# A change to a kernel

A Trainium2 kernel in Tile for eight cores. Each change is traced through the code before it is run; then its result is given, and at the end why.

## The inputs

From the reference program:

~~~python
kernel_name = 'mk_xattn_ffn_d1_seqx_r4_f18d63'
~~~

The reference program's inputs, by name, type and shape, before any split over the cores:

~~~text
x: bfloat16 [32, 112, 256]
ctx_1024: bfloat16 [32, 375, 256]
L0_xattn_ln_l_w: bfloat16 [256]
L0_xattn_ln_l_b: bfloat16 [256]
L0_xattn_ln_c_w: bfloat16 [256]
L0_xattn_ln_c_b: bfloat16 [256]
L0_xattn_Wq: bfloat16 [256, 1024]
L0_xattn_Wkv: bfloat16 [256, 2048]
L0_xattn_Wo: bfloat16 [1024, 256]
L0_xattn_bo: bfloat16 [256]
L0_ffn_w1_w: bfloat16 [1024, 256]
L0_ffn_w1_s: bfloat16 [1024]
L0_ffn_w2_w: bfloat16 [1024, 256]
L0_ffn_w2_s: bfloat16 [1024]
L0_ffn_h1_w: bfloat16 [1024, 1024]
L0_ffn_h1_s: bfloat16 [1024]
L0_ffn_h2_w: bfloat16 [1024, 1024]
L0_ffn_h2_s: bfloat16 [1024]
L0_ffn_w3_w: bfloat16 [256, 1024]
L0_ffn_w3_s: bfloat16 [256]
~~~

## The kernel

This version passes the check below.

~~~python
import concourse.bass as bass
import concourse.tile as tile
from concourse import mybir
from concourse.masks import make_identity
BF = mybir.dt.bfloat16
F32 = mybir.dt.float32
ACT = mybir.ActivationFunctionType
ALU = mybir.AluOpType
PSUM = bass.MemoryType.PSUM
NB = 4
N = 112
S = 375
SP_ = 125
D = 256
H = 16
DH = 64
INNER = 1024
HID = 1024
EPS = 1e-5
CLIP = 11.0
NWARM = 44
GROUPS = [list(range(8))]
ORDER = (
    15, 27, 32, 37, 57, 22, 42, 46, 61, 71, 52, 77, 67, 92, 0, 82, 115, 7, 87, 122,
    13, 95, 105, 101, 135, 112, 125, 141, 132, 145, 460, 490, 466, 470, 496, 167, 476, 157, 151, 1020,
    172, 162, 510, 177, 540, 1052, 516, 183, 1027, 480, 520, 1032, 530, 547, 526, 188, 537, 550, 1037, 487,
    1041, 1057, 560, 1046, 1078, 192, 262, 1100, 201, 2514, 207, 257, 566, 590, 1107, 453, 580, 1132, 596, 1112,
    196, 448, 587, 2519, 556, 443, 1062, 1137, 570, 1066, 267, 1143, 500, 252, 1118, 576, 458, 272, 506, 2572,
    214, 278, 1071, 1180, 2567, 1121, 1082, 1126, 1187, 283, 1089, 1146, 2582, 288, 1151, 1157, 2577, 301, 228, 2524,
    1162, 296, 362, 293, 347, 240, 1192, 218, 352, 230, 1198, 357, 246, 223, 2529, 367, 1201, 1090, 1212, 373,
    1206, 1217, 600, 236, 1097, 1260, 606, 1222, 2587, 1238, 2534, 1226, 640, 2592, 1231, 630, 378, 1292, 646, 1297,
    610, 636, 1267, 309, 1303, 381, 660, 2603, 617, 670, 620, 397, 676, 1242, 650, 1169, 386, 627, 666, 657,
    391, 1272, 2613, 680, 1249, 2607, 700, 311, 710, 317, 706, 687, 690, 2539, 1340, 717, 323, 696, 1170, 1372,
    1278, 740, 2598, 1377, 1281, 790, 1177, 1250, 746, 2544, 1286, 797, 325, 1306, 1257, 760, 1383, 331, 1317, 810,
    1347, 335, 1352, 2618, 816, 2549, 800, 2622, 766, 1420, 1311, 1357, 807, 341, 780, 1322, 730, 786, 1427, 2628,
    750, 1361, 1329, 1432, 720, 1366, 757, 770, 1386, 1397, 1452, 1391, 404, 1457, 1438, 2637, 2643, 1500, 1441, 1402,
    1446, 2632, 1409, 776, 1532, 736, 1537, 726, 1478, 1330, 1507, 406, 2554, 412, 820, 1543, 1512, 1463, 850, 417,
    1466, 840, 1517, 1337, 826, 1580, 1471, 857, 2304, 1410, 1521, 1587, 420, 846, 1482, 880, 1557, 426, 1592, 1489,
    900, 887, 906, 1598, 2648, 1417, 1526, 1612, 1546, 2559, 950, 1617, 2305, 956, 2652, 1551, 1622, 920, 1601, 2312,
    1490, 2564, 1562, 926, 1638, 430, 2317, 1606, 2322, 940, 1497, 436, 890, 2328, 947, 1660, 896, 2662, 1569, 1626,
    910, 2333, 1692, 830, 916, 1697, 2338, 860, 1631, 1667, 870, 836, 1703, 1672, 2698, 2340, 930, 1642, 2346, 1678,
    2682, 1740, 2693, 1649, 867, 1681, 2703, 937, 1686, 2730, 1772, 1706, 2673, 1777, 1711, 1747, 2736, 1783, 2678, 1722,
    876, 2747, 2668, 2705, 1752, 1717, 1758, 1570, 1729, 2658, 1761, 1650, 2711, 1577, 1766, 2715, 2722, 1786, 1657, 1820,
    1798, 1791, 2727, 2350, 1827, 2740, 2688, 2356, 1832, 1730, 2752, 960, 980, 1837, 1802, 1841, 1737, 2360, 1809, 966,
    1877, 1852, 1846, 970, 2367, 986, 2755, 2372, 2377, 2760, 1857, 2383, 2765, 977, 1900, 2388, 2770, 1863, 1932, 1810,
    1866, 2392, 1000, 2777, 1871, 2395, 1817, 2780, 2401, 1006, 1882, 2785, 1937, 1889, 2830, 1907, 1943, 2790, 1912, 2836,
    2805, 1918, 2847, 2840, 1921, 2795, 2852, 1926, 1980, 1958, 1946, 2012, 1951, 2017, 2801, 1962, 2811, 2023, 2815, 1987,
    1969, 1992, 1890, 2822, 2060, 1997, 2827, 2001, 990, 2067, 2006, 2855, 2038, 2072, 996, 2880, 2092, 2026, 2885, 2077,
    2097, 2031, 2860, 1897, 2103, 2865, 2081, 2042, 2870, 2086, 2117, 2049, 1970, 2106, 2877, 2890, 2111, 1977, 2895, 2122,
    2140, 2409, 2901, 1010, 2906, 2172, 2147, 2129, 2152, 2050, 2177, 2157, 1017, 2220, 2057, 2410, 2252, 2227, 2130, 2182,
    2257, 2161, 3000, 2232, 2166, 2975, 2262, 2417, 2186, 2238, 3005, 2198, 2422, 2191, 2427, 2137, 2910, 2241, 2980, 2202,
    2246, 2985, 2277, 2433, 2209, 2266, 2935, 2438, 2271, 2990, 2443, 2915, 2996, 2282, 2920, 2289, 2925, 3010, 2931, 3015,
    2940, 3021, 2945, 3026, 2950, 2445, 2210, 2956, 2452, 2290, 2961, 2217, 3040, 2297, 3030, 3046, 3057, 2455, 3037, 3050,
    2461, 3065, 3062, 3075, 3071, 2465, 3082, 3087, 2965, 2472, 2477, 2482, 3090, 2972, 2488, 3095, 3100, 2493, 3105, 3115,
    2497, 3111, 3120, 2500, 3125, 2507, 3130, 3363, 3368, 3200, 3388, 3136, 3225, 3206, 3394, 3165, 3231, 3217, 3170, 3242,
    3175, 3374, 3396, 3140, 3145, 3210, 3404, 3376, 3235, 3222, 3180, 3247, 3150, 3384, 3186, 3155, 3275, 3161, 3280, 3285,
    3290, 3250, 3296, 3255, 3260, 3265, 3190, 3271, 3300, 3197, 3305, 3408, 3310, 3414, 3325, 3330, 3335, 3340, 3416, 3315,
    3346, 3424, 3321, 3350, 3357, 3428, 3448, 3434, 3454, 3436, 3456, 3444, 3464,
)
def input_shard_spec():
    b = (("core_a", "core_b", "hbm"), None, None)
    return {"x": b, "ctx_1024": b}
class Res:
    def __init__(self, cap):
        self.cap, self.allocs = cap, []
class Tok:
    def __init__(self, res):
        self.res, self.users, self.left, self.end, self.idx, self.tile = res, 0, 0, 0, None, None
class Step:
    def __init__(self, engs, fn, prio, deps, acq, use, lat, ready):
        self.engs, self.fn, self.prio, self.deps = engs, fn, prio, deps
        self.acq, self.use, self.lat, self.ready = acq, use, lat, ready
        self.end = None
class Sched:
    ENGINES = ("PE", "ACT", "DVE", "POOL", "SP")
    def __init__(self):
        self.steps = []
    def add(self, engs, fn, prio, deps=(), acq=(), use=(), lat=None, ready=0):
        s = Step(engs, fn, prio, [d for d in deps if d is not None], list(acq), list(use), lat, ready)
        for t in set(s.acq + s.use):
            t.users += 1
            t.left += 1
        self.steps.append(s)
        return s
    def run(self):
        assert sorted(o // 5 for o in ORDER) == list(range(len(self.steps)))
        for o in ORDER:
            s, e = self.steps[o // 5], self.ENGINES[o % 5]
            assert e in s.engs
            for k in s.acq:
                k.idx = len(k.res.allocs) % k.res.cap
                k.res.allocs.append(k)
            s.fn(e)
PR = {
    "ln": -120, "tr": -1510, "q": -780, "k": -3250, "v": 4040, "v2": 7980,
    "qk": 6380, "mx": -410, "clip": 1540, "pv": -2870, "xb": 5700, "w": -1000,
    "ch0": -1170, "ch1": -10110, "ch2": -2290, "ch3": -880, "sc": 5680, "f1": -1200,
    "f1e": -4470, "h1": 2920, "h1e": 3690, "exc": 6729, "h2": 19380, "h2e": -6990,
}
def mmc(cols):
    return 0.5128 * cols
def kernel(tc, ins, outs):
    nc = tc.nc
    x, ctx = ins["x"], ins["ctx_1024"]
    Wq, Wkv, Wo = ins["L0_xattn_Wq"], ins["L0_xattn_Wkv"], ins["L0_xattn_Wo"]
    out = outs[0]
    V, A, G, P = nc.vector, nc.scalar, nc.gpsimd, nc.tensor
    with (
        tc.tile_pool(name="const", bufs=1) as cp,
        tc.tile_pool(name="ps_proj", bufs=4, space=PSUM) as pproj,
        tc.tile_pool(name="ps_s", bufs=2, space=PSUM) as pss,
    ):
        def bufs(n, shape, dt, name):
            return [cp.tile(shape, dt, name=f"{name}{i}") for i in range(n)]
        ctx_sb = bufs(NB, [SP_, 3, D], BF, "ctx")
        x_sb = cp.tile([N, NB, D], BF, name="x_sb")
        wq = cp.tile([128, 2, INNER], BF, name="wq")
        wkv = cp.tile([128, 2, 2 * INNER], BF, name="wkv")
        wo = cp.tile([128, 8, D], BF, name="wo")
        vec_sb = cp.tile([8, 128], BF, name="vec_sb")
        s_bc = bufs(4, [128, HID], BF, "s_bc")
        bo_bc = cp.tile([N, D], BF, name="bo_bc")
        s3_bc = cp.tile([128, D], BF, name="s3_bc")
        ident = cp.tile([128, 128], BF, name="ident")
        nhalf = cp.tile([128, 4], F32, name="nhalf")
        vec = cp.tile([128, 8], F32, name="vec")
        NPB = 4
        vaug = bufs(2, [128, 3, H, DH + 1], BF, "vaug")
        pbuf = bufs(NPB, [N, 4, 384], BF, "pbuf")
        ptb = bufs(NPB, [128, 12 * N + 16], BF, "ptb")
        w1T = cp.tile([128, 2, HID], BF, name="w1T")
        w2T = cp.tile([128, 2, HID], BF, name="w2T")
        h1T = cp.tile([128, 8, HID], BF, name="h1T")
        h2T = cp.tile([128, 8, HID], BF, name="h2T")
        w3T = cp.tile([128, 8, D], BF, name="w3T")
        cz = bufs(2, [128, 4, D], BF, "cz")
        cT = bufs(2, [128, 2, S], BF, "cT")
        kT = bufs(2, [128, 8, S], BF, "kT")
        qT = cp.tile([128, 8, NB, 128], BF, name="qT")
        xb = cp.tile([N, NB, D], F32, name="xb")
        x1 = cp.tile([N, NB, D], F32, name="x1")
        zT = cp.tile([128, 2, NB, N], BF, name="zT")
        NSC = 5
        scl = bufs(NSC, [N, 2, S + 1], F32, "scl")
        mx = bufs(NSC, [N, 2], F32, "mx")
        bias = bufs(NSC, [N, 2], F32, "bias")
        osb = bufs(2, [N, INNER], BF, "osb")
        oT = bufs(2, [128, 8, N], BF, "oT")
        rcs = bufs(2, [N, 4], F32, "rc")
        wk_v = Wkv[:, :].rearrange("(k p) o -> p k o", p=128)
        wq_v = Wq[:, :].rearrange("(k p) o -> p k o", p=128)
        HI = INNER // 2
        def load_ctx(b):
            nc.sync.dma_start(out=ctx_sb[b][:], in_=ctx[b].rearrange("(p j) d -> p j d", j=3))
        load_ctx(0)
        A.dma_start(out=x_sb[:, 0:1, :], in_=x[0:1, :, :].rearrange("b n d -> n b d"))
        rows = {}
        r = 0
        for nm in ["L0_xattn_ln_c_w", "L0_xattn_ln_c_b", "L0_xattn_ln_l_w", "L0_xattn_ln_l_b"]:
            A.dma_start(out=vec_sb[r:r + 2, :], in_=ins[nm][:].rearrange("(r p) -> r p", p=128))
            rows[nm] = r
            r += 2
        nc.sync.dma_start(out=wkv[:, :, 0:HI], in_=wk_v[:, :, 0:HI])
        nc.sync.dma_start(out=wq[:, :, 0:HI], in_=wq_v[:, :, 0:HI])
        nc.sync.dma_start(out=wkv[:, :, HI:INNER], in_=wk_v[:, :, HI:INNER])
        nc.sync.dma_start(out=wq[:, :, HI:], in_=wq_v[:, :, HI:])
        nc.sync.dma_start(out=wkv[:, :, INNER:INNER + HI], in_=wk_v[:, :, INNER:INNER + HI])
        load_ctx(1)
        nc.sync.dma_start(out=x_sb[:, 1:, :], in_=x[1:, :, :].rearrange("b n d -> n b d"))
        nc.sync.dma_start(out=wkv[:, :, INNER + HI:], in_=wk_v[:, :, INNER + HI:])
        load_ctx(2)
        load_ctx(3)
        nc.sync.dma_start(out=bo_bc[:], in_=ins["L0_xattn_bo"][:].unsqueeze(0).to_broadcast([N, D]))
        nc.sync.dma_start(out=wo[:], in_=Wo[:, :].rearrange("(j p) o -> p j o", p=128))
        for k, nm in enumerate(["L0_ffn_w1_s", "L0_ffn_w2_s", "L0_ffn_h1_s", "L0_ffn_h2_s"]):
            nc.sync.dma_start(out=s_bc[k][:], in_=ins[nm][:].unsqueeze(0).to_broadcast([128, HID]))
        nc.sync.dma_start(out=s3_bc[:], in_=ins["L0_ffn_w3_s"][:].unsqueeze(0).to_broadcast([128, D]))
        def col(nm, k):
            return vec[:, rows[nm] + k:rows[nm] + k + 1]
        make_identity(nc, ident[:])
        G.memset(nhalf[:], -0.5)
        sc = Sched()
        R_pj, R_sps = Res(4), Res(2)
        def alloc(tok, pool, shape, dt, name):
            tok.tile = pool.tile(shape, dt, name=name)
            return tok.tile
        def pj(tok, dt=F32):
            return alloc(tok, pproj, [128, 512 if dt == F32 else 1024], dt, "pj")
        def copy(e, o, i):
            A.copy(o, i) if e == "ACT" else V.tensor_copy(o, i)
        nln = [0]
        etab = cp.tile([128, 1], F32, name="etab")
        G.memset(etab[:], 0.0)
        def layernorm(parts, deps, prio, hold=None, act=False):
            i = nln[0]
            nln[0] += 1
            nt = sum(len(p[0]) for p in parts)
            rws = max(p[2] for p in parts)
            st = cp.tile([128, nt, 6], F32, name=f"st{i}")
            mv = cp.tile([128, nt, 2], F32, name=f"mv{i}")
            ve = cp.tile([128, nt], F32, name=f"ve{i}")
            rs = cp.tile([128, nt], F32, name=f"rs{i}")
            nm = cp.tile([128, nt], F32, name=f"nm{i}")
            if len(parts) > 1:
                G.memset(ve[:], 1.0)
                G.memset(mv[:], 0.0)
            idx, s1, j0 = [], [], 0
            for src, dst, r, mul, add, engs, ready, tok in parts:
                for j in range(len(src)):
                    s1.append(sc.add({"DVE": 335}, lambda e, j=j, j0=j0, src=src, r=r: V.bn_stats(st[:r, j0 + j, :], src[j]), prio, deps, ready=ready))
                idx.append(j0)
                j0 += len(src)
            def aggr(e):
                for p, j0 in zip(parts, idx):
                    for j in range(len(p[0])):
                        V.bn_aggr(mv[:p[2], j0 + j, :], st[:p[2], j0 + j, :])
            def root(e):
                for p, j0 in zip(parts, idx):
                    r, n = p[2], len(p[0])
                    G.tensor_scalar(ve[:r, j0:j0 + n], mv[:r, j0:j0 + n, 1], p[3], p[4], ALU.mult, ALU.add)
                G.tensor_tensor(rs[:rws, :], ve[:rws, :], nhalf[:rws, :nt], ALU.pow)
            def aggr1(e, p=None, j0=0):
                r, n = p[2], len(p[0])
                for j in range(n):
                    V.bn_aggr(mv[:r, j0 + j, :], st[:r, j0 + j, :])
                V.tensor_scalar(ve[:r, j0:j0 + n], mv[:r, j0:j0 + n, 1], p[3], p[4], ALU.mult, ALU.add)
            def sqrt(e, r, n, j0):
                A.activation(ve[:r, j0:j0 + n], ve[:r, j0:j0 + n], ACT.Sqrt)
            def recip(e, r, n, j0):
                V.reciprocal(rs[:r, j0:j0 + n], ve[:r, j0:j0 + n])
            need_nm = [set(p[5]) != {"DVE"} for p in parts]
            def negm(e):
                G.tensor_scalar(nm[:rws, :], mv[:rws, :, 0], -1.0, None, ALU.mult)
                G.tensor_tensor(nm[:rws, :], nm[:rws, :], rs[:rws, :], ALU.mult)
            if act:
                s3, prev = [], None
                for n, (p, j0) in enumerate(zip(parts, idx)):
                    r, w = p[2], len(p[0])
                    pr = prio - 50 + 25 * n
                    a = sc.add({"DVE": 75 * w + 70}, lambda e, p=p, j0=j0: aggr1(e, p, j0), pr, s1[j0:j0 + w])
                    prev = sc.add({"ACT": 200}, lambda e, r=r, w=w, j0=j0: sqrt(e, r, w, j0), pr, [a, prev], ready=1400)
                    s3.append(sc.add({"DVE": 75}, lambda e, r=r, w=w, j0=j0: recip(e, r, w, j0), pr, [prev]))
                sc.add({"ACT": 1500}, lambda e: A.activation(etab[:], etab[:], ACT.Exp), prio - 4000, [prev])
            else:
                s2 = sc.add({"DVE": 75 * nt + 60}, aggr, prio, s1)
                s3 = sc.add({"POOL": 750 + 80 * nt + 153 * len(parts)}, root, prio, [s2])
                sn = sc.add({"POOL": 330}, negm, prio, [s3]) if any(need_nm) else s3
            out_steps = []
            for (src, dst, r, mul, add, engs, ready, tok), j0, need in zip(parts, idx, need_nm):
                n = len(src)
                s4 = s3[len(out_steps)] if act else sn if need else s3
                res = []
                more = []
                if hold and out_steps:
                    more = [out_steps[0][0]]
                for j in range(n):
                    def ap(e, j=j, c=j0 + j, src=src, dst=dst, r=r):
                        if e == "DVE":
                            V.tensor_scalar(dst(j), src[j], mv[:r, c, 0:1], rs[:r, c:c + 1], ALU.subtract, ALU.mult)
                        elif e == "ACT":
                            A.activation(dst(j), src[j], ACT.Identity, scale=rs[:r, c:c + 1], bias=nm[:r, c:c + 1])
                        else:
                            G.tensor_scalar(dst(j), src[j], rs[:r, c:c + 1], nm[:r, c:c + 1], ALU.mult, ALU.add)
                    res.append(sc.add(dict(engs), ap, prio, [s4] + more + (res[:1] if tok else []), acq=[tok] if tok and j == 0 else (),
                                      use={t for t in (tok, hold) if t}))
                out_steps.append(res)
            return out_steps
        def vec_t(dst, src, n):
            tok = Tok(R_pj)
            a = sc.add({"PE": 60}, lambda e: P.transpose(pj(tok, BF)[:, 0:n], src[:], ident[0:n, 0:n]), -900 if n == 8 else 900,
                       ready=5000 if n == 8 else 14000, acq=[tok])
            return sc.add({"DVE": 80}, lambda e: V.tensor_copy(dst[:], tok.tile[:, 0:n]), -900 if n == 8 else 900, [a], use=[tok])
        s_vec = vec_t(vec, vec_sb, 8)
        def memsets(e):
            G.memset(qT[:, :, :, N:].rearrange("p m b n -> p (m b) n"), 0.0)
            for t in vaug:
                G.memset(t[:, :, :, DH:DH + 1], 1.0)
            for t in pbuf:
                G.memset(t[:, :, S:384], 0.0)
            for t in ptb:
                G.memset(t[:, 12 * N:], 0.0)
        s_mem = sc.add({"POOL": 1500}, memsets, -500, ready=6500)
        t_warm = Tok(R_pj)
        def warm(e):
            w = pj(t_warm)[:, 0:128]
            for _ in range(NWARM):
                P.matmul(w, lhsT=ident[:], rhs=ident[:], start=True, stop=True)
        sc.add({"PE": 4500}, warm, -3000, ready=1200, acq=[t_warm])
        R_cz, R_cT, R_kT, R_va = Res(2), Res(2), Res(2), Res(2)
        t_cT = [Tok(R_cT) for _ in range(NB)]
        t_kT = [Tok(R_kT) for _ in range(NB)]
        t_va = [Tok(R_va) for _ in range(NB)]
        ctx_ready = [2700, 9500, 12000, 13000]
        x_ready = [3200, 10000, 10000, 10000]
        czT = bufs(2, [128, 8, 128], BF, "czT")
        lTb = bufs(2, [128, 2, N], BF, "lT")
        R_lT, R_czT = Res(2), Res(2)
        for t in cz:
            G.memset(t[96:, :, :], 0.0)
        s_cT, s_q = [], {}
        for b in range(NB):
            pr, prt = (b * 800 + PR["ln"], b * 800 + PR["tr"]) if b else (-1000, -750)
            t_lT, t_cz, t_czT = Tok(R_lT), Tok(R_cz), Tok(R_czT)
            pc = ([ctx_sb[b][:, j, :] for j in range(3)], lambda j, t=t_cz: cz[t.idx][:SP_, j, :], SP_, 1.0, EPS,
                  {"POOL": 550, "DVE": 256, "ACT": 490} if b else {"DVE": 256}, ctx_ready[b], t_cz)
            px = ([x_sb[:, b, :]], lambda j, t=t_cz: cz[t.idx][:N, 3, :], N, 1.0 + EPS, EPS * EPS,
                  {"POOL": 550, "DVE": 256, "ACT": 490} if b else {"DVE": 256}, x_ready[b], None)
            ap, apx = layernorm([pc, px], ap[:1] if b else (), pr, t_cz, act=b == 0)
            wc = [(col("L0_xattn_ln_c_w", k), col("L0_xattn_ln_c_b", k)) for k in range(2)]
            wl = [(col("L0_xattn_ln_l_w", k), col("L0_xattn_ln_l_b", k)) for k in range(2)]
            def affine(e, o, i, w):
                if e == "ACT":
                    A.activation(o, i, ACT.Identity, scale=w[0], bias=w[1])
                else:
                    (V if e == "DVE" else G).tensor_scalar(o, i, w[0], w[1], ALU.mult, ALU.add)
            ev = []
            if b:
                def xbar(e, t=t_cz, u=t_czT):
                    nc.sync.dma_start_transpose(out=czT[u.idx][:], in_=cz[t.idx][:].rearrange("p j d -> p (j d)"))
                xb_ = sc.add({"SP": 1220}, xbar, prt, ap + apx + ([xb_] if b > 1 else []), acq=[t_czT, t_cT[b]], use=[t_cz], lat=1900)
            for k in range(2):
                tok = Tok(R_pj)
                def tr(e, k=k, tok=tok, t=t_cz):
                    tp = pj(tok, BF)
                    for j in range(3):
                        P.transpose(tp[:, j * 126:j * 126 + SP_], cz[t.idx][:SP_, j, k * 128:(k + 1) * 128], ident[0:SP_, 0:SP_])
                def evac(e, b=b, k=k, tok=tok, u=t_czT, w=wc[k]):
                    if b:
                        i = czT[u.idx][:, 0:6, :].rearrange("p (j k) s -> p j k s", k=2)[:, :, k, 0:SP_]
                    else:
                        i = tok.tile[:, 0:378].rearrange("p (j s) -> p j s", j=3)[:, :, 0:SP_]
                    affine(e, cT[t_cT[b].idx][:, k, :].rearrange("p (j s) -> p j s", j=3), i, w)
                if b:
                    a, us, en = xb_, t_czT, {"POOL": 830, "DVE": 385, "ACT": 600}
                else:
                    a, us, en = sc.add({"PE": 200}, tr, prt, ap, acq=[tok] + ([] if k else [t_cT[b]]), use=[t_cz]), tok, {"DVE": 381, "ACT": 550}
                s_tr0 = s_tr0 if k else a
                ev.append(sc.add(en, evac, prt, [a, s_tr0, s_vec], use=[us, t_cT[b]]))
            s_cT.append(ev)
            tok = Tok(R_pj)
            def trx(e, tok=tok, t=t_cz):
                tp = pj(tok, BF)
                for k in range(2):
                    P.transpose(tp[:, k * N:(k + 1) * N], cz[t.idx][:N, 3, k * 128:(k + 1) * 128], ident[0:N, 0:N])
            def evx(e, b=b, tok=tok, t=t_lT, u=t_czT, wl=wl):
                for k in range(2):
                    i = czT[u.idx][:, 6 + k, 0:N] if b else tok.tile[:, k * N:(k + 1) * N]
                    affine(e, lTb[t.idx][:, k, :], i, wl[k])
            if b:
                a, us, en = xb_, t_czT, {"POOL": 600, "DVE": 330}
            else:
                a, us, en = sc.add({"PE": 130}, trx, prt, apx, acq=[tok], use=[t_cz]), tok, {"DVE": 480, "ACT": 660}
            s_lT = sc.add(en, evx, prt, [a, s_vec], acq=[t_lT], use=[us, t_lT])
            for m0, nm in (((0, 2), (2, 2), (4, 4)) if b == 0 else ((0, 4), (4, 4))):
                tok = Tok(R_pj)
                def mm(e, b=b, m0=m0, nm=nm, tok=tok, t=t_lT):
                    ps = pj(tok)
                    for m in range(nm):
                        for k in range(2):
                            P.matmul(ps[:, m * N:(m + 1) * N], lhsT=wq[:, k, (m0 + m) * 128:(m0 + m + 1) * 128], rhs=lTb[t.idx][:, k, :], start=(k == 0), stop=(k == 1))
                def evac(e, b=b, m0=m0, nm=nm, tok=tok):
                    o, i = qT[:, m0:m0 + nm, b, 0:N], tok.tile[:, 0:nm * N].rearrange("p (m n) -> p m n", n=N)
                    if e == "DVE":
                        V.tensor_scalar(o, i, DH ** -0.5, None, ALU.mult)
                    else:
                        A.mul(o, i, DH ** -0.5)
                pq = (8 * b + m0) * 100 + PR["q"]
                a = sc.add({"PE": 115 * nm}, mm, pq, [s_lT], acq=[tok], use=[t_lT], ready=6000 if m0 < 4 else 7500)
                sq = sc.add({"DVE": nm * 117 + 65, "ACT": nm * 93 + 51}, evac, pq, [a], use=[tok])
                for m in range(m0, m0 + nm):
                    s_q[b, m] = sq
        def xb_prep(j):
            return lambda e: G.tensor_tensor(xb[:, j, :], x_sb[:, j, :], bo_bc[:], ALU.add)
        s_xb = [sc.add({"POOL": 700}, xb_prep(j), PR["xb"], ready=16000) for j in range(NB)]
        vrows = [128, 128, S - 256]
        s_k, s_v = {}, {}
        for b in range(NB):
            for m in range(8):
                tok = Tok(R_pj)
                def mm(e, b=b, m=m, tok=tok):
                    ps = pj(tok)
                    for k in range(2):
                        P.matmul(ps[:, 0:S], lhsT=wkv[:, k, m * 128:(m + 1) * 128], rhs=cT[t_cT[b].idx][:, k, :], start=(k == 0), stop=(k == 1))
                def evac(e, b=b, m=m, tok=tok):
                    copy(e, kT[t_kT[b].idx][:, m, :], tok.tile[:, 0:S])
                pr = (8 * b + m) * 100 + PR["k"]
                a = sc.add({"PE": 385}, mm, pr, s_cT[b] + ([k0] if m else []), acq=[tok] + ([] if m else [t_kT[b]]),
                           use=[t_cT[b]], ready=5200 if m < 4 else 7000)
                k0 = k0 if m else a
                s_k[b, m] = sc.add({"ACT": 363, "DVE": 455}, evac, pr, [a], use=[tok, t_kT[b]])
            for hf in range(2):
                for c in range(3):
                    tok = Tok(R_pj)
                    def mm(e, b=b, c=c, hf=hf, tok=tok):
                        ps, r = pj(tok), vrows[c]
                        for k in range(2):
                            P.matmul(ps[:r, :], lhsT=cT[t_cT[b].idx][:, k, c * 128:c * 128 + r],
                                     rhs=wkv[:, k, INNER + hf * 512:INNER + (hf + 1) * 512], start=(k == 0), stop=(k == 1))
                    def evac(e, b=b, c=c, hf=hf, tok=tok):
                        r = vrows[c]
                        copy(e, vaug[t_va[b].idx][:r, c, hf * 8:(hf + 1) * 8, 0:DH], tok.tile[:r, :].rearrange("p (h d) -> p h d", d=DH))
                    pr = 800 * b + PR["v2" if hf else "v"]
                    first = hf == 0 and c == 0
                    a = sc.add({"PE": 527}, mm, pr, s_cT[b] + ([] if first else [v0]), acq=[tok] + ([t_va[b]] if first else []),
                               use=[t_cT[b]], ready=11000)
                    v0 = a if first else v0
                    s_v[b, hf, c] = sc.add({"ACT": 478, "DVE": 597}, evac, pr, [a, s_mem], use=[tok, t_va[b]])
        NS = 8 * NB
        R_scl, R_pb, R_pt, R_os, R_oT = Res(NSC), Res(NPB), Res(NPB), Res(2), Res(2)
        t_sps = [Tok(R_sps) for _ in range(NS)]
        t_scl = [Tok(R_scl) for _ in range(NS)]
        t_pb = [Tok(R_pb) for _ in range(NS // 2)]
        t_pt = [Tok(R_pt) for _ in range(NS // 2)]
        t_os = [Tok(R_os) for _ in range(NB)]
        t_oT = [Tok(R_oT) for _ in range(NB)]
        s_exp, s_exp0, s_tp, s_pv, s_qk = {}, {}, {}, {}, {}
        for i in range(NS):
            b, m = divmod(i, 8)
            g = i // 2
            pr = i * 100
            def qk(e, i=i, b=b):
                for n in (i, i + 1):
                    m, t = n % 8, alloc(t_sps[n], pss, [128, 2, 512], F32, "sps")
                    for hh in range(2):
                        P.matmul(t[:, hh, 0:S], lhsT=qT[hh * 64:(hh + 1) * 64, m, b, :], rhs=kT[t_kT[b].idx][hh * 64:(hh + 1) * 64, m, :], start=True, stop=True)
            def rowmax(hh, i=i):
                def f(e):
                    n = t_scl[i].idx
                    V.tensor_scalar(scl[n][:, hh, 0:S], t_sps[i].tile[:N, hh, 0:S], -CLIP, None, ALU.max, ALU.max, accum_out=mx[n][:, hh:hh + 1])
                return f
            def mkbias(e, i=i):
                n = t_scl[i].idx
                (V if e == "DVE" else G).tensor_scalar(bias[n][:], mx[n][:], CLIP, -1.0, ALU.min, ALU.mult)
            def exps(hh, i=i, g=g):
                def f(e):
                    n = t_scl[i].idx
                    A.activation(pbuf[t_pb[g].idx][:, (i % 2) * 2 + hh, 0:S], scl[n][:, hh, 0:S], ACT.Exp, bias=bias[n][:, hh:hh + 1])
                return f
            def clip(h0, h1, g=g):
                def f(e):
                    p = pbuf[t_pb[g].idx][:, h0:h1, 0:S]
                    (V if e == "DVE" else G).tensor_scalar(p, p, 1.0, None, ALU.min)
                return f
            if i % 2 == 0:
                s_qk[i] = s_qk[i + 1] = sc.add({"PE": 610}, qk, pr + PR["qk"], [s_mem, s_k[b, m], s_q[b, m], s_k[b, m + 1], s_q[b, m + 1], s_qk.get(i - 1)],
                                               acq=[t_sps[i], t_sps[i + 1]], use=[t_kT[b]])
            a = s_qk[i]
            r0 = sc.add({"DVE": 455}, rowmax(0), pr + PR["mx"], [a], acq=[t_scl[i]], use=[t_sps[i]])
            r1 = sc.add({"DVE": 455}, rowmax(1), pr + PR["mx"], [a, r0], use=[t_sps[i], t_scl[i]])
            bi = sc.add({"POOL": 180, "DVE": 72}, mkbias, pr + PR["mx"] + 10, [r1], use=[t_scl[i]])
            e0 = sc.add({"ACT": 499}, exps(0), pr, [bi, s_exp.get(i - 1), s_mem], acq=[t_pb[g]] if i % 2 == 0 else [], use=[t_scl[i], t_pb[g]])
            s_exp0[i] = e0
            s_exp[i] = e1 = sc.add({"ACT": 499}, exps(1), pr, [bi, e0], use=[t_scl[i], t_pb[g]])
            if i % 2 == 0:
                continue
            c0 = sc.add({"POOL": 1310, "DVE": 167}, clip(0, 1), pr - 100, [s_exp0[i - 1]], use=[t_pb[g]])
            cl = sc.add({"DVE": 362}, clip(1, 4), pr + PR["clip"], [e1, s_exp[i - 1]], use=[t_pb[g]])
            def ptr(e, g=g):
                nc.sync.dma_start_transpose(out=ptb[t_pt[g].idx][:, 0:12 * N].rearrange("p (c n) -> p c n", n=N),
                                            in_=pbuf[t_pb[g].idx][:].rearrange("p h s -> p (h s)"))
            s_tp[g] = sc.add({"SP": 1500}, ptr, pr + 60, [cl, c0, s_tp.get(g - 1)], acq=[t_pt[g]], use=[t_pb[g]], lat=1900)
            gg = g % 4
            tok, t_rc = Tok(R_pj), None
            def pv(e, b=b, g=g, gg=gg, tok=tok):
                PT, va = ptb[t_pt[g].idx], vaug[t_va[b].idx]
                ops = pj(tok)[:, 0:4 * (DH + 1)].rearrange("p (h d) -> p h d", d=DH + 1)
                for hh in range(4):
                    for c in range(3):
                        r = vrows[c]
                        o0 = (hh * 3 + c) * N
                        P.matmul(ops[:, hh, :], lhsT=PT[:r, o0:o0 + 128], rhs=va[:r, c, gg * 4 + hh, :], start=(c == 0), stop=(c == 2))
            def pvev(e, b=b, g=g, gg=gg, tok=tok):
                ops, rc = tok.tile[:, 0:4 * (DH + 1)].rearrange("p (h d) -> p h d", d=DH + 1), rcs[g % 2]
                V.reciprocal(rc[:], ops[:N, :, DH])
                V.tensor_tensor(
                    osb[t_os[b].idx][:, gg * 256:(gg + 1) * 256].rearrange("p (h d) -> p h d", d=DH),
                    ops[:N, :, 0:DH], rc[:].unsqueeze(2).to_broadcast([N, 4, DH]), ALU.mult)
            a = sc.add({"PE": 400}, pv, pr + PR["pv"], [s_tp[g]] + [s_v[b, gg // 2, c] for c in range(3)], acq=[tok], use=[t_pt[g], t_va[b]])
            s_pv[g] = sc.add({"DVE": 460}, pvev, pr + PR["pv"] + 10, [a, s_pv.get(g - 1)], acq=[t_os[b]] if gg == 0 else [], use=[tok, t_os[b]])
        R_fz = Res(2)
        fz = bufs(2, [N, D], BF, "fz")
        s_zT, s_x1 = {}, {}
        for b in range(NB):
            rush = b in (1, NB - 1)
            pr = PR[f"ch{b}"]
            if not rush:
                def otr(e, b=b):
                    nc.sync.dma_start_transpose(out=oT[t_oT[b].idx][:], in_=osb[t_os[b].idx][:])
                so = sc.add({"SP": 1100}, otr, pr, [s_pv[4 * b + gg] for gg in range(4)], acq=[t_oT[b]], use=[t_os[b]], lat=1900)
            else:
                tok = Tok(R_pj)
                def otr(e, b=b, tok=tok):
                    tp = pj(tok, BF)
                    for j in range(8):
                        P.transpose(tp[:, j * N:(j + 1) * N], osb[t_os[b].idx][:, j * 128:(j + 1) * 128], ident[0:N, 0:N])
                def otev(e, b=b, tok=tok):
                    copy(e, oT[t_oT[b].idx][:].rearrange("p j n -> p (j n)"), tok.tile[:, 0:8 * N])
                a = sc.add({"PE": 520}, otr, pr, [s_pv[4 * b + gg] for gg in range(4)], acq=[tok], use=[t_os[b]])
                so = sc.add({"DVE": 530, "ACT": 800}, otev, pr, [a], acq=[t_oT[b]], use=[tok])
            tok = Tok(R_pj)
            def womm(e, b=b, tok=tok):
                ps = pj(tok)
                for j in range(8):
                    P.matmul(ps[:N, 0:D], lhsT=oT[t_oT[b].idx][:, j, :], rhs=wo[:, j, :], start=(j == 0), stop=(j == 7))
            def woev(e, b=b, tok=tok):
                V.tensor_tensor(x1[:, b, :], tok.tile[:N, 0:D], xb[:, b, :], ALU.add)
            a = sc.add({"PE": 1050}, womm, pr, [so], acq=[tok], use=[t_oT[b]])
            s_x1[b] = sc.add({"DVE": 331}, woev, pr, [a, s_xb[b]], use=[tok])
            t_fz = Tok(R_fz)
            (ap,) = layernorm([([x1[:, b, :]], lambda j, t=t_fz: fz[t.idx][:], N, 1.0, EPS,
                                {"DVE": 330, "ACT": 490} if rush else {"POOL": 550, "ACT": 490}, 0, t_fz)], [s_x1[b]], pr)
            tok = Tok(R_pj)
            def ztr(e, t=t_fz, tok=tok):
                tp = pj(tok, BF)
                for k in range(2):
                    P.transpose(tp[:, k * N:(k + 1) * N], fz[t.idx][:, k * 128:(k + 1) * 128], ident[0:N, 0:N])
            def zev(e, b=b, tok=tok):
                copy(e, zT[:, :, b, :], tok.tile[:, 0:2 * N].rearrange("p (k n) -> p k n", k=2))
            a = sc.add({"PE": 130}, ztr, pr, ap, acq=[tok], use=[t_fz])
            s_zT[b] = sc.add({"DVE": 190, "ACT": 240}, zev, pr, [a], use=[tok])
        s_w = {}
        wpieces = [("w1", w1T[:], ins["L0_ffn_w1_w"][:, :]), ("w2", w2T[:], ins["L0_ffn_w2_w"][:, :])]
        for key, t, nm in (("h1", h1T, "L0_ffn_h1_w"), ("h2", h2T, "L0_ffn_h2_w")):
            for q in range(4):
                wpieces.append((f"{key}{q}", t[:, :, q * 256:(q + 1) * 256], ins[nm][q * 256:(q + 1) * 256, :]))
        wpieces.insert(10, ("w3", w3T[:], ins["L0_ffn_w3_w"][:, :]))
        prev = None
        for n, (key, o, i) in enumerate(wpieces):
            prev = s_w[key] = sc.add({"SP": 2115}, lambda e, o=o, i=i: nc.sync.dma_start_transpose(out=o, in_=i), n * 200 + PR["w"],
                                     [prev], lat=1900, ready=15000)
        def scaled(view, s_, deps, prio):
            def f(e):
                (V if e == "DVE" else G).tensor_tensor(view, view, s_, ALU.mult)
            return sc.add({"POOL": 2100, "DVE": 600}, f, prio, deps)
        s_sc = {}
        for n, (key, t) in enumerate((("w1", w1T), ("w2", w2T))):
            s_sc[key] = [scaled(t[:, k, :], s_bc[n][:], [s_w[key]], PR["sc"] + n) for k in range(2)]
        for n, (key, t) in enumerate((("h1", h1T), ("h2", h2T))):
            for q in range(4):
                c = slice(q * 256, (q + 1) * 256)
                s_sc[f"{key}{q}"] = [scaled(t[:, 4 * h:4 * h + 4, c], s_bc[2 + n][:, c].unsqueeze(1).to_broadcast([128, 4, 256]),
                                            [s_w[f"{key}{q}"]], PR["sc"] + 200 + 800 * n + q * 100) for h in range(2)]
        def fold(k):
            return lambda e: (V if e == "DVE" else G).tensor_tensor(w3T[:, k, :], w3T[:, k, :], s3_bc[:], ALU.mult)
        s_fold = [sc.add({"POOL": 550, "DVE": 200}, fold(k), 5000, [s_w["w3"]]) for k in range(8)]
        R_sil = Res(2)
        sil = bufs(2, [128, 4 * N], F32, "sil")
        hbuf = bufs(4, [128, 8, 2 * N], BF, "hbuf")
        raw = bufs(2, [128, 8, N], F32, "raw")
        y = cp.tile([N, NB, D], BF, name="y")
        done = s_exp[NS - 1]
        s_y, s_raw1, h1_out = {}, [], {}
        UC = 448 / 1.2 + 51
        UV = 510 / .96
        excursion = []
        def ffn(b, early, prf, peh, w3p):
            hb = 2 * (b // 2)
            hs = slice((b % 2) * N, (b % 2) * N + N)
            hA, hB = hbuf[hb][:, :, hs], hbuf[hb + 1][:, :, hs]
            hC = hA
            s_a = []
            for u in range(2):
                ta, tb, ts = Tok(R_pj), Tok(R_pj), Tok(R_sil)
                def mm(tok, w, u=u):
                    def f(e):
                        ps = pj(tok)
                        for m in range(4):
                            c = (4 * u + m) * 128
                            for k in range(2):
                                P.matmul(ps[:, m * N:(m + 1) * N], lhsT=w[:, k, c:c + 128], rhs=zT[:, k, b, :], start=(k == 0), stop=(k == 1))
                    return f
                def th(e, ta=ta, ts=ts):
                    A.activation(sil[ts.idx][:], ta.tile[:, 0:4 * N], ACT.Tanh, scale=0.5)
                def gate(e, ta=ta, ts=ts):
                    V.scalar_tensor_tensor(sil[ts.idx][:], sil[ts.idx][:], 1.0, ta.tile[:, 0:4 * N], ALU.add, ALU.mult)
                def gate2(e, tb=tb, ts=ts, u=u):
                    V.scalar_tensor_tensor(hA[:, 4 * u:4 * u + 4, :], tb.tile[:, 0:4 * N].rearrange("p (m n) -> p m n", n=N), 0.5,
                                           sil[ts.idx][:].rearrange("p (m n) -> p m n", n=N), ALU.mult, ALU.mult)
                p1, p2 = prf[0] + 40 * u, peh[0] + 40 * u
                a1 = sc.add({"PE": 8 * mmc(N)}, mm(ta, w1T), p1, [s_zT[b]] + s_sc["w1"], acq=[ta])
                t1 = sc.add({"ACT": UC}, th, p2, [a1], acq=[ts], use=[ta])
                b1 = sc.add({"PE": 8 * mmc(N)}, mm(tb, w2T), p1 + 5, [s_zT[b], a1] + s_sc["w2"], acq=[tb])
                t2 = sc.add({"DVE": UV}, gate, p2, [t1], use=[ta, ts])
                s_a.append(sc.add({"DVE": UV}, gate2, p2, [t2, b1], use=[tb, ts]))
            src, s_src = hA, s_a
            for li, (w, key, dst) in enumerate(((h1T, "h1", hB), (h2T, "h2", hC))):
                s_n = []
                for u in range(2):
                    tok = Tok(R_pj)
                    def mm(m, tok=tok, w=w, src=src, u=u):
                        def f(e):
                            ps = tok.tile if m else pj(tok)
                            c = (4 * u + m) * 128
                            for k in range(8):
                                P.matmul(ps[:, m * N:(m + 1) * N], lhsT=w[:, k, c:c + 128], rhs=src[:, k, :], start=(k == 0), stop=(k == 7))
                        return f
                    def evac(e, tok=tok, u=u, dst=dst, b=b):
                        i = tok.tile[:, 0:4 * N].rearrange("p (m n) -> p m n", n=N)
                        if early:
                            copy(e, raw[b][:, 4 * u:4 * u + 4, :], i)
                        else:
                            A.activation(dst[:, 4 * u:4 * u + 4, :], i, ACT.Gelu)
                    p1, p2 = prf[1 + li] + 40 * u, peh[1 + li] + 40 * u
                    a = None
                    for m in range(4):
                        a = sc.add({"PE": 8 * mmc(N)}, mm(m), p1, s_src + s_sc[f"{key}{2 * u + m // 2}"] + [a] + ([] if early else [done]),
                                   acq=[] if m else [tok], use=[tok])
                    s_n.append(sc.add({"ACT": UC, "DVE": UV} if early else {"ACT": UC}, evac, p2, [a] + ([] if early else [done]), use=[tok]))
                if early:
                    def gelu2(e, b=b, dst=dst):
                        A.activation(dst[:], raw[b][:], ACT.Gelu)
                    if li == 0:
                        excursion.append((gelu2, s_n))
                        yield
                        s_n = [excursion[-1]]
                    else:
                        s_n = [sc.add({"ACT": 840}, gelu2, p2, s_n + [done])]
                src, s_src = dst, s_n
            tok = Tok(R_pj)
            def mm3(e, tok=tok):
                ps = pj(tok)
                for k in range(8):
                    P.matmul(ps[:N, 0:D], lhsT=hC[:, k, :], rhs=w3T[:, k, :], start=(k == 0), stop=(k == 7))
            def yev(e, tok=tok):
                V.tensor_tensor(y[:, b, :], tok.tile[:N, 0:D], x1[:, b, :], ALU.add)
            a = sc.add({"PE": 1050}, mm3, w3p, s_src + s_fold, acq=[tok])
            s_y[b] = sc.add({"DVE": 331}, yev, w3p, [a, s_x1[b]], use=[tok])
            yield
        fe = [ffn(b, True, [PR[k] + 20 * b for k in ("f1", "h1", "h2")], [PR[k] + 20 * b for k in ("f1e", "h1e", "h2e")], 6350 + b) for b in range(2)]
        for g in fe:
            next(g)
        gel = [g for g, _ in excursion]
        excursion.append(sc.add({"ACT": 2566 + 1680}, lambda e: [g(e) for g in gel], PR["exc"], [d for _, ds in excursion for d in ds]))
        for g in fe:
            next(g)
        for b, base, w3p in ((2, 6200, 6650), (3, 6400, 6700)):
            p = [base + 100 * i for i in range(3)]
            next(ffn(b, False, p, p, w3p))
        host = [kT[0], kT[1], vaug[0], vaug[1]]
        flat = ["p m s -> p (m s)", "p m s -> p (m s)", "p c h d -> p (c h d)", "p c h d -> p (c h d)"]
        ev = [t[:].rearrange(f)[0:N, 0:8 * D].rearrange("p (r f) -> p r f", r=8) for t, f in zip(host, flat)]
        pieces = [(0, 0, N), (1, 0, N), (2, 0, N), (3, 0, 64), (3, 64, N)]
        box = {}
        def opening(e):
            box["cm"] = tc.collective(replica_groups=GROUPS, shared_outs=ev, sems=len(pieces))
            box["cc"] = box["cm"].__enter__()
        def send(n, b, p0, p1):
            def f(e):
                cc = box["cc"]
                inc = cc.remote_dma_broadcast_einops(ev[b][p0:p1], y[p0:p1, b, :], remote_sem=cc.sems[n], repeat="R p f -> S p R f")
                cc.wait_inc(cc.sems[n], inc, acquire=[ev[b][p0:p1]])
            return f
        def store(b, p0, p1):
            return lambda e: nc.sync.dma_start(out=out[:, p0:p1, :].rearrange("(r b) n d -> n r b d", b=NB)[:, :, b, :], in_=ev[b][p0:p1])
        s_open = sc.add({"POOL": 300}, opening, 9000, [s_pv[NS // 2 - 1], s_zT[3], s_w["h23"], s_w["w3"]], lat=2000)
        prev = s_open
        for n, (b, p0, p1) in enumerate(pieces):
            prev = sc.add({"POOL": 100}, send(n, b, p0, p1), 9000, [s_y[b], prev], lat=500)
            moved = sc.add({"SP": 11.5 * (p1 - p0)}, lambda e: None, 9000 + 10 * n, [prev])
            wait = sc.add({"ACT": 0}, lambda e: None, 9001 + 10 * n, [moved], lat=1000)
            sc.add({"SP": 12.3 * (p1 - p0)}, store(b, p0, p1), 9001 + 10 * n, [wait])
        engines = {mybir.EngineType.PE, mybir.EngineType.Activation, mybir.EngineType.DVE, mybir.EngineType.Pool, mybir.EngineType.SP}
        with tc.manual_schedule(engines=engines):
            sc.run()
            box["cm"].__exit__(None, None, None)
~~~

## The check

Each version is built for the chip and then run in the instruction-level simulator with its race detector on. The run must end, and the outputs must be finite and agree with the reference within bounds. A version can fail by a data race, a semaphore race, a deadlock, NaN or inf, wrong values, a read of memory that it has not written, or a refusal by the build. The simulator fills memory that was never written with NaN and refuses most reads of bytes that still belong to an earlier tile. Tile gives a tile its slot at its first write; tiles of one tag take their slots in the order in which the code first writes them, while other ready work may be reordered; a deadlock over slots is found when the kernel is built.

## Change 1, to the kernel above

~~~diff
--- before.py
+++ after.py
@@ -21,39 +21,39 @@
 NWARM = 44
 GROUPS = [list(range(8))]
 ORDER = (
-    15, 27, 32, 37, 57, 22, 42, 46, 61, 71, 52, 77, 67, 92, 0, 82, 115, 7, 87, 122,
-    13, 95, 105, 101, 135, 112, 125, 141, 132, 145, 460, 490, 466, 470, 496, 167, 476, 157, 151, 1020,
-    172, 162, 510, 177, 540, 1052, 516, 183, 1027, 480, 520, 1032, 530, 547, 526, 188, 537, 550, 1037, 487,
-    1041, 1057, 560, 1046, 1078, 192, 262, 1100, 201, 2514, 207, 257, 566, 590, 1107, 453, 580, 1132, 596, 1112,
-    196, 448, 587, 2519, 556, 443, 1062, 1137, 570, 1066, 267, 1143, 500, 252, 1118, 576, 458, 272, 506, 2572,
-    214, 278, 1071, 1180, 2567, 1121, 1082, 1126, 1187, 283, 1089, 1146, 2582, 288, 1151, 1157, 2577, 301, 228, 2524,
-    1162, 296, 362, 293, 347, 240, 1192, 218, 352, 230, 1198, 357, 246, 223, 2529, 367, 1201, 1090, 1212, 373,
-    1206, 1217, 600, 236, 1097, 1260, 606, 1222, 2587, 1238, 2534, 1226, 640, 2592, 1231, 630, 378, 1292, 646, 1297,
-    610, 636, 1267, 309, 1303, 381, 660, 2603, 617, 670, 620, 397, 676, 1242, 650, 1169, 386, 627, 666, 657,
-    391, 1272, 2613, 680, 1249, 2607, 700, 311, 710, 317, 706, 687, 690, 2539, 1340, 717, 323, 696, 1170, 1372,
-    1278, 740, 2598, 1377, 1281, 790, 1177, 1250, 746, 2544, 1286, 797, 325, 1306, 1257, 760, 1383, 331, 1317, 810,
-    1347, 335, 1352, 2618, 816, 2549, 800, 2622, 766, 1420, 1311, 1357, 807, 341, 780, 1322, 730, 786, 1427, 2628,
-    750, 1361, 1329, 1432, 720, 1366, 757, 770, 1386, 1397, 1452, 1391, 404, 1457, 1438, 2637, 2643, 1500, 1441, 1402,
-    1446, 2632, 1409, 776, 1532, 736, 1537, 726, 1478, 1330, 1507, 406, 2554, 412, 820, 1543, 1512, 1463, 850, 417,
-    1466, 840, 1517, 1337, 826, 1580, 1471, 857, 2304, 1410, 1521, 1587, 420, 846, 1482, 880, 1557, 426, 1592, 1489,
-    900, 887, 906, 1598, 2648, 1417, 1526, 1612, 1546, 2559, 950, 1617, 2305, 956, 2652, 1551, 1622, 920, 1601, 2312,
-    1490, 2564, 1562, 926, 1638, 430, 2317, 1606, 2322, 940, 1497, 436, 890, 2328, 947, 1660, 896, 2662, 1569, 1626,
-    910, 2333, 1692, 830, 916, 1697, 2338, 860, 1631, 1667, 870, 836, 1703, 1672, 2698, 2340, 930, 1642, 2346, 1678,
-    2682, 1740, 2693, 1649, 867, 1681, 2703, 937, 1686, 2730, 1772, 1706, 2673, 1777, 1711, 1747, 2736, 1783, 2678, 1722,
-    876, 2747, 2668, 2705, 1752, 1717, 1758, 1570, 1729, 2658, 1761, 1650, 2711, 1577, 1766, 2715, 2722, 1786, 1657, 1820,
-    1798, 1791, 2727, 2350, 1827, 2740, 2688, 2356, 1832, 1730, 2752, 960, 980, 1837, 1802, 1841, 1737, 2360, 1809, 966,
-    1877, 1852, 1846, 970, 2367, 986, 2755, 2372, 2377, 2760, 1857, 2383, 2765, 977, 1900, 2388, 2770, 1863, 1932, 1810,
-    1866, 2392, 1000, 2777, 1871, 2395, 1817, 2780, 2401, 1006, 1882, 2785, 1937, 1889, 2830, 1907, 1943, 2790, 1912, 2836,
-    2805, 1918, 2847, 2840, 1921, 2795, 2852, 1926, 1980, 1958, 1946, 2012, 1951, 2017, 2801, 1962, 2811, 2023, 2815, 1987,
-    1969, 1992, 1890, 2822, 2060, 1997, 2827, 2001, 990, 2067, 2006, 2855, 2038, 2072, 996, 2880, 2092, 2026, 2885, 2077,
-    2097, 2031, 2860, 1897, 2103, 2865, 2081, 2042, 2870, 2086, 2117, 2049, 1970, 2106, 2877, 2890, 2111, 1977, 2895, 2122,
-    2140, 2409, 2901, 1010, 2906, 2172, 2147, 2129, 2152, 2050, 2177, 2157, 1017, 2220, 2057, 2410, 2252, 2227, 2130, 2182,
-    2257, 2161, 3000, 2232, 2166, 2975, 2262, 2417, 2186, 2238, 3005, 2198, 2422, 2191, 2427, 2137, 2910, 2241, 2980, 2202,
-    2246, 2985, 2277, 2433, 2209, 2266, 2935, 2438, 2271, 2990, 2443, 2915, 2996, 2282, 2920, 2289, 2925, 3010, 2931, 3015,
+    15, 27, 32, 42, 46, 37, 52, 57, 61, 71, 67, 22, 177, 183, 0, 7, 77, 92, 13, 82,
+    115, 87, 122, 105, 95, 135, 112, 101, 145, 142, 125, 151, 460, 490, 466, 167, 470, 496, 157, 476,
+    172, 162, 131, 272, 540, 278, 510, 547, 480, 516, 520, 487, 188, 1020, 526, 192, 530, 1052, 550, 206,
+    203, 262, 560, 196, 537, 580, 1027, 214, 566, 1032, 590, 556, 1057, 453, 596, 570, 2514, 1037, 257, 1041,
+    587, 448, 1100, 1046, 1062, 267, 500, 1078, 1066, 1107, 576, 507, 2519, 1071, 228, 1112, 1132, 218, 1082, 240,
+    1137, 443, 230, 2572, 246, 1089, 1180, 1143, 236, 1118, 2567, 223, 1121, 1187, 458, 1126, 600, 1157, 2524, 1192,
+    1146, 640, 2583, 607, 630, 646, 1197, 2577, 610, 636, 660, 1212, 616, 670, 2529, 666, 252, 620, 676, 367,
+    1090, 1217, 626, 373, 650, 1151, 1097, 1260, 656, 1222, 1162, 680, 1201, 2534, 1292, 283, 700, 1206, 1297, 2588,
+    1226, 710, 1237, 1267, 706, 690, 2592, 716, 1169, 1272, 1231, 687, 1303, 696, 288, 1340, 1242, 730, 291, 303,
+    362, 1249, 1372, 720, 298, 736, 1377, 726, 347, 1383, 352, 1278, 309, 2613, 1170, 357, 1281, 1286, 1177, 2539,
+    1306, 1317, 1347, 1311, 1250, 1352, 1322, 1420, 1257, 311, 2544, 317, 1358, 323, 1427, 1361, 740, 1432, 1366, 790,
+    1397, 747, 1438, 1386, 378, 325, 797, 1329, 381, 2618, 2622, 760, 386, 397, 335, 332, 766, 2549, 1452, 391,
+    810, 2628, 1457, 800, 816, 2632, 780, 1500, 786, 1462, 2607, 806, 404, 341, 1532, 2603, 1391, 1537, 1330, 1441,
+    2554, 2597, 750, 820, 1446, 1402, 850, 1507, 1466, 1512, 756, 1543, 826, 412, 418, 1580, 1409, 407, 1471, 1337,
+    1518, 2638, 1521, 1482, 420, 1587, 856, 2304, 880, 1557, 426, 1592, 900, 886, 1612, 2559, 950, 1526, 1598, 907,
+    920, 2653, 956, 1410, 1617, 926, 430, 2642, 1546, 940, 1622, 436, 1417, 2305, 2564, 1551, 947, 1478, 1601, 2647,
+    840, 1606, 2312, 890, 1638, 1626, 1562, 1660, 1489, 2317, 896, 910, 2322, 2662, 846, 2328, 830, 1631, 917, 860,
+    1569, 836, 1692, 2333, 870, 1642, 2336, 2698, 930, 1697, 2693, 770, 866, 1667, 1649, 1672, 776, 2703, 1490, 876,
+    937, 1740, 1678, 1703, 1497, 2673, 1681, 2340, 1772, 2346, 1570, 1718, 1686, 1777, 2730, 1706, 1577, 2705, 1711, 1783,
+    1747, 2668, 1650, 2711, 1752, 2715, 2736, 1657, 1758, 1820, 2658, 2747, 1761, 1766, 2722, 2350, 1786, 2727, 2740, 2356,
+    1722, 960, 1798, 1827, 1729, 980, 1832, 966, 2360, 2752, 1791, 1838, 2688, 987, 1841, 970, 1802, 1846, 1878, 2367,
+    2755, 1809, 976, 2372, 2760, 2377, 1852, 2383, 2765, 1857, 1730, 2682, 1862, 1900, 2677, 2388, 1866, 1737, 2770, 2391,
+    1932, 1000, 2776, 1937, 2395, 1907, 1810, 2401, 1943, 1871, 1912, 2830, 1817, 1006, 1980, 1918, 2836, 1882, 2805, 1921,
+    2012, 1889, 2840, 1926, 2017, 1958, 2815, 2847, 1946, 1951, 1987, 2780, 2023, 1992, 2811, 2785, 1962, 1998, 2790, 2822,
+    1969, 2001, 2060, 2827, 2006, 2038, 1890, 2852, 2026, 2795, 2067, 2031, 2855, 2072, 2801, 2860, 2042, 2078, 2865, 2092,
+    2049, 2081, 2870, 2097, 2086, 1970, 1897, 2103, 2876, 2880, 2118, 1977, 2106, 2885, 2890, 2111, 2409, 2895, 2122, 2140,
+    2901, 2129, 2050, 2906, 2172, 990, 2057, 1010, 2147, 2410, 2152, 2177, 2158, 1017, 2220, 2183, 997, 2130, 2252, 2227,
+    2161, 3000, 2257, 2166, 2975, 2232, 2186, 2263, 2980, 2417, 2191, 2238, 2422, 2985, 2198, 2427, 2241, 2137, 2910, 2246,
+    2990, 2202, 2278, 2266, 2935, 2209, 2997, 2271, 2915, 2433, 2920, 2282, 2925, 2289, 2438, 3005, 2931, 3010, 2443, 3015,
     2940, 3021, 2945, 3026, 2950, 2445, 2210, 2956, 2452, 2290, 2961, 2217, 3040, 2297, 3030, 3046, 3057, 2455, 3037, 3050,
     2461, 3065, 3062, 3075, 3071, 2465, 3082, 3087, 2965, 2472, 2477, 2482, 3090, 2972, 2488, 3095, 3100, 2493, 3105, 3115,
-    2497, 3111, 3120, 2500, 3125, 2507, 3130, 3363, 3368, 3200, 3388, 3136, 3225, 3206, 3394, 3165, 3231, 3217, 3170, 3242,
-    3175, 3374, 3396, 3140, 3145, 3210, 3404, 3376, 3235, 3222, 3180, 3247, 3150, 3384, 3186, 3155, 3275, 3161, 3280, 3285,
+    2497, 3111, 3120, 2500, 3125, 2506, 3130, 3363, 3200, 3368, 3388, 3136, 3225, 3206, 3394, 3165, 3231, 3217, 3170, 3242,
+    3175, 3374, 3396, 3210, 3140, 3222, 3145, 3404, 3376, 3235, 3180, 3247, 3150, 3384, 3186, 3155, 3275, 3161, 3280, 3285,
     3290, 3250, 3296, 3255, 3260, 3265, 3190, 3271, 3300, 3197, 3305, 3408, 3310, 3414, 3325, 3330, 3335, 3340, 3416, 3315,
     3346, 3424, 3321, 3350, 3357, 3428, 3448, 3434, 3454, 3436, 3456, 3444, 3464,
 )
~~~

### Trace

1. The diff has one hunk. It rewrites the tuple `ORDER`, lines one to about forty-three; every other line is the same. It alters the sequence in which `run` calls `s.fn(e)`, the engine `o % 5` of some steps, and through `k.idx = len(k.res.allocs) % k.res.cap` the slot order of `cz`, `cT`, `kT`, `vaug`, `scl`, `pbuf`, `ptb` and the PSUM tag `pj`. No shape, pool, semaphore or DMA line changes.

2. What ORDER decides. `run` does `s, e = self.steps[o // 5], self.ENGINES[o % 5]`, then asserts only `e in s.engs` and that the steps form a permutation. The lists `s.deps` are never consulted in `run`. Instructions are therefore emitted in ORDER's sequence under `tc.manual_schedule`, and a dependency can only be drawn from accesses in that sequence. A reader listed ahead of its writer is emitted ahead of it; the later write then becomes a write after a read, not a producer.

3. Step numbers, from the order of `sc.add`. `vec_t` gives 0 (PE) and 1 (DVE); `memsets` is 2; `warm` is 3. For b=0, `layernorm` adds four `bn_stats`: 4, 5, 6 for the ctx part, 7 for x. With `act` true follow aggr1 8, sqrt 9, recip 10, then 11, 12, 13 for x, then the `etab` Exp 14. Applies are 15, 16, 17 and 18. Then come `tr` 19, evac 20, `tr` 21, evac 22, `trx` 23, `evx` 24, and the q pieces 25 to 30. Old entries agree: 46 is step 9 on ACT, 115 is step 23 on PE.

4. Step numbers for b=1 to 3, where `act` is false. For b=1, `bn_stats` are 31 to 34, aggr 35, root 36, negm 37, applies 38 to 41, xbar 42 (214 is step 42 on SP, which fits), evacs 43 and 44, `evx` 45, q 46 to 49. That is 19 steps. b=2 starts at 50 with aggr 54 and root 55; b=3 starts at 69 with aggr 73 and root 74. `xb_prep` is 88 to 91 and the first K matmul is 92, entry 460 on PE, which fits.

5. First entries by hand. New: `15, 27, 32, 42, 46, 37, 52, 57, 61, 71, 67, 22, 177, 183, 0, 7, 77, ...`. That is warm, stats j=1, stats j=2, then step 8 on DVE, and step 4 only at entry 22, eleven places after the start. Does step 8 need step 4? Its body is `for j in range(n): V.bn_aggr(mv[:r, j0 + j, :], st[:r, j0 + j, :])` with n=3 and j0=0. At j=0 it reads `st[:125, 0, :]`. The only writer of that row is `V.bn_stats(st[:r, j0 + j, :], src[j])` with j=0, which is step 4. The old order has 22 directly before 42; the new one has it after.

6. Could those bytes be initialised elsewhere? In `layernorm` the memsets are `G.memset(ve[:], 1.0)` and `G.memset(mv[:], 0.0)`; `st` gets none. `st0` is a uniquely named tile in the bufs=1 pool. So the j=0 aggregate reads six floats in each of 125 partitions that nothing has written. Its result goes through `ve`, Sqrt, `recip` and apply 15 into `cz[..., 0, :]`, and from there into K and V of batch 0.

7. Is b=0 a single slip? Entries 177 and 183 come next: aggr 35 and root 36 of b=1. The stats of b=1 are 157, 162, 167 and 172. They appear later, on lines two and three: `167, 470, 496, 157, 476, 172, 162`. So aggr 35 reads all four rows of `st1` before any of them is written; the first access of `st1` in the whole program is a read, although Tile gives a tile its slot at its first write. Root then computes from that aggregate.

8. Middle and last trips. b=2: entries 272 and 278 (steps 54, 55) stand on line three, while 262, 267, 257 and 252 (steps 50 to 53) come after them. b=3: 367 (step 73) ends line six and 373 (step 74) follows on line seven, while 362, 347, 352 and 357 (steps 69 to 72) come later. The same inversion thus hits every batch.

9. Could Vector queue timing rescue step 8? No. Step 4 is on the same engine, DVE, and is emitted later, and the Trainium skill's PSUM page describes VectorE's queue as strict FIFO. The read goes first on every schedule.

10. Other places, briefly. `105` before `95` swaps the two `tr` transposes; `t_cT[0]` is acquired by step 19 (95), and both evacs, 112 and 101, come after it, so `t_cT[b].idx` is set in time. `115` (trx) follows 92, which writes `cz[..., 3, :]`, and 92 follows 77, which acquires `t_cz`. These close.

11. Engine legality of changed entries. 206 is step 41 on ACT, 203 is step 40 on POOL, both in the apply's `{"POOL": 550, "DVE": 256, "ACT": 490}`. 142 and 131 are steps 28 and 26, q evacs on DVE and ACT, allowed. 1358 is step 271, `mkbias` for i=8, on POOL and reading SBUF `mx`, allowed. 2506 is step 501, `zev` on ACT, allowed. No assertion is found to fire among these.

12. The first scores pair: 1020 (step 204) needs K evacs 93 and 95 (466, 476), q evac 26 (131) and the memsets (13). All four precede it in the new order, so it closes.

13. Weighing. The certain fault is that `bn_aggr` reads `st` rows ahead of the `bn_stats` that write them: one row of `st0`, and all of `st1`, `st2` and `st3`. It needs no special timing. It should be met as a read of never-written memory, either when the untouched `st1` is read or when the DVE reaches step 8. Next likeliest is that the NaN filling is reported as NaN on the way. A deadlock or a build refusal ranks behind. The forecast is failure by an unwritten read.

Verdict before the run: it reads memory that it has not written, or goes out of bounds (chance of passing: 2 in 100).

### Result

The version read memory that it had not written, or went out of bounds.

~~~text
concourse.bass_interp.WorkerFailure: Worker process crashed during simulation: 1 (exit code 1), 2 (exit code 1), 3 (exit code 1), 4 (exit code 1), 5 (exit code 1), 6 (exit code 1), 7 (exit code 1), 8 (exit code 1)
Worker 1 raised RuntimeError: Attempt to read data for sbuf tensor st0_203 (id: 75) accessed memory that's uninitialized
(The other workers' errors are in this exception's `raised`, and on stderr.)
~~~

## Trying a fix

Steps 5 and 6 of the trace found the fault: `st0_203` is the `st0` whose row 0 entry 42 reads before entry 22 writes it. Steps 7 and 8 list the same slip in batches 1 to 3. The repair must list every `bn_stats` before its aggregate and root.

~~~diff
--- before.py
+++ after.py
@@ -22,14 +22,14 @@
 GROUPS = [list(range(8))]
 ORDER = (
-    15, 27, 32, 42, 46, 37, 52, 57, 61, 71, 67, 22, 177, 183, 0, 7, 77, 92, 13, 82,
+    15, 27, 32, 22, 42, 46, 37, 52, 57, 61, 71, 67, 0, 7, 77, 92, 13, 82,
     115, 87, 122, 105, 95, 135, 112, 101, 145, 142, 125, 151, 460, 490, 466, 167, 470, 496, 157, 476,
-    172, 162, 131, 272, 540, 278, 510, 547, 480, 516, 520, 487, 188, 1020, 526, 192, 530, 1052, 550, 206,
+    172, 162, 177, 183, 131, 540, 510, 547, 480, 516, 520, 487, 188, 1020, 526, 192, 530, 1052, 550, 206,
     203, 262, 560, 196, 537, 580, 1027, 214, 566, 1032, 590, 556, 1057, 453, 596, 570, 2514, 1037, 257, 1041,
     587, 448, 1100, 1046, 1062, 267, 500, 1078, 1066, 1107, 576, 507, 2519, 1071, 228, 1112, 1132, 218, 1082, 240,
     1137, 443, 230, 2572, 246, 1089, 1180, 1143, 236, 1118, 2567, 223, 1121, 1187, 458, 1126, 600, 1157, 2524, 1192,
-    1146, 640, 2583, 607, 630, 646, 1197, 2577, 610, 636, 660, 1212, 616, 670, 2529, 666, 252, 620, 676, 367,
-    1090, 1217, 626, 373, 650, 1151, 1097, 1260, 656, 1222, 1162, 680, 1201, 2534, 1292, 283, 700, 1206, 1297, 2588,
+    1146, 640, 2583, 607, 630, 646, 1197, 2577, 610, 636, 660, 1212, 616, 670, 2529, 666, 252, 272, 278, 620, 676,
+    1090, 1217, 626, 650, 1151, 1097, 1260, 656, 1222, 1162, 680, 1201, 2534, 1292, 283, 700, 1206, 1297, 2588,
     1226, 710, 1237, 1267, 706, 690, 2592, 716, 1169, 1272, 1231, 687, 1303, 696, 288, 1340, 1242, 730, 291, 303,
-    362, 1249, 1372, 720, 298, 736, 1377, 726, 347, 1383, 352, 1278, 309, 2613, 1170, 357, 1281, 1286, 1177, 2539,
+    362, 1249, 1372, 720, 298, 736, 1377, 726, 347, 1383, 352, 1278, 309, 2613, 1170, 357, 367, 373, 1281, 1286, 1177, 2539,
     1306, 1317, 1347, 1311, 1250, 1352, 1322, 1420, 1257, 311, 2544, 317, 1358, 323, 1427, 1361, 740, 1432, 1366, 790,
     1397, 747, 1438, 1386, 378, 325, 797, 1329, 381, 2618, 2622, 760, 386, 397, 335, 332, 766, 2549, 1452, 391,
~~~

In all four batches the statistics now precede the aggregate, and 188, 283 and 378 still follow their roots. Each moved entry appears once, so the permutation assertion holds. None of the moved steps acquires a token, so slot order is unchanged. Following the PSUM, `scl`, `pbuf`, `ptb`, `cT`, `kT` and `vaug` rotations through the new order finds no reuse ahead of a last reader. An overlooked inversion elsewhere is the remaining risk. Chance of passing: 91 in 100.

The patched version passed the check.

The run confirms the cause for `st0`; the patched version was not run on a chip. The patch cures the fault. It moves seven entries and keeps the rest of the new list, giving up only the early places of those aggregates and roots beside later work. The moves for `st1` to `st3` follow from the code, but no run tested any of them alone. The code shows no further inversion to mend.

## Why change 1 failed

The deciding rule comes from the code: `run` replays `ORDER` and never reads `s.deps`, so the list alone sets issue order. Before the change these lines were protected only by their places, each aggregate standing after its statistics. A chip would be harmed (not run): VectorE's queue is strict FIFO according to the Trainium skill's PSUM page, so the aggregate takes leftover bytes, and wrong statistics flow into `cz` and batch 0's K and V.

The trace in hindsight. Step 5 decided it, with step 6 excluding a memset of `st`.

Step 1 is false in "lines one to about forty-three": `ORDER` has 35 lines, of which 31 change. It is also false in listing `cz`, `cT`, `kT`, `vaug`, `scl`, `pbuf` and `ptb` among the altered slot orders: the acquiring steps of each stand in the same sequence in both versions (for `cz`, entries 77, 192, 288, 381; for `kT`, 460, 600, 740, 880). Of the names it lists only `pj` is taken in a new order, for example 105 before 95.

Step 8 is false in "367 (step 73) ends line six and 373 (step 74) follows on line seven": 367 ends the seventh line and 373 stands on the eighth. The inversion itself is right.

The run settles which of step 13's alternatives showed: the read at step 8, not that of the untouched `st1`, and as an unwritten read, not NaN.

To carry over. When an edit permutes a hand-written issue list whose replay ignores the declared dependencies, check for every step that reads a buffer that each step writing the values it reads stands earlier in the list, and that a reuse of the bytes does not stand ahead of their last reader, for every batch.
